# A change to a kernel

A Trainium2 kernel in Tile for eight cores. Each change is traced through the code before it is run; then its result is given, and at the end why.

## The inputs

From the reference program:

~~~python
kernel_name = 'mk_macaron_d1_jaxref_r8_f5131b'
~~~

The reference program's inputs, by name, type and shape, before any split over the cores:

~~~text
L0_attn_hidden_states: bfloat16 [4, 512, 256]
L0_attn_w_qkv: bfloat16 [768, 256]
L0_attn_w_o: bfloat16 [256, 256]
L0_ffn_Wg: bfloat16 [256, 8]
L0_ffn_w1: bfloat16 [8, 256, 1024]
L0_ffn_w2: bfloat16 [8, 1024, 256]
~~~

## The kernel

This version passes the check below.

~~~python
import ml_dtypes
import numpy as np
import concourse.bass as bass
import concourse.tile as tile
from concourse import mybir
from concourse.libnrt import (
    CoreAddress,
    get_dma_mask_from_physical,
    logical_to_physical_core_id,
)
F32 = mybir.dt.float32
BF = mybir.dt.bfloat16
ALU = mybir.AluOpType
AF = mybir.ActivationFunctionType
AX = mybir.AxisListType
E = 8
NS = 88
TS = 7 * NS
PIECES = [(q, min(128, TS - q)) for q in range(0, TS, 128)] + [(TS, NS)]
CAP = 640.0
NEG = -30000.0
def input_shard_spec():
    return {"L0_attn_hidden_states": (("core_a", "core_b"), None, None)}
def _tables():
    p = np.arange(128)
    us = (p[:, None] < p[None, :]).astype(np.float32)
    tri = np.where(p[None, :] <= p[:, None], 0.0, NEG)
    j = np.arange(NS)[None, :]
    bf = np.concatenate(
        [
            np.eye(128),
            1024.0 * np.eye(128) - us,
            tri,
            j - p[:, None],
            j - p[:, None] - 128,
            -np.ones((128, 128)),
            np.ones((128, 128)),
        ],
        axis=1,
    )
    core = np.zeros((8, 128, 44), np.float32)
    for c in range(8):
        b, h = c // 2, c % 2
        own = [4 * b + h, 4 * b + 3 - h]
        glob = [4 * (r // 2) + (r % 2 if t == 0 else 3 - r % 2) for r in range(8) for t in range(2)]
        for t in range(2):
            core[c, :, t * 16 : (t + 1) * 16] = [
                float(g < own[t] and not (t == 1 and g == own[0])) for g in glob
            ]
        core[c, :, 32] = h
        core[c, :, 33] = 1 - h
        core[c, :, 34] = 0.0 if h else NEG
        core[c, :, 35] = NEG if h else 0.0
        core[c, :, 36] = -((p % 32) == 16).astype(np.float32)
        core[c, :, 37] = p
        core[c, :, 38] = p + 128
        core[c, :, 39] = 1e-5
    return bf.astype(ml_dtypes.bfloat16), core
def _route(arm, rank):
    dst = logical_to_physical_core_id(arm.logical - arm.logical % 8 + rank, arm.node_id_4)
    a = CoreAddress.from_physical(dst)
    return dict(pid=a.pnc, routing_id=a.rid, dma_engine_mask=get_dma_mask_from_physical(arm.pa.phys, dst))
def kernel(tc: tile.TileContext, ins: dict, outs: list) -> None:
    nc = tc.nc
    x_d = ins["L0_attn_hidden_states"]
    wqkv_d = ins["L0_attn_w_qkv"]
    wo_d = ins["L0_attn_w_o"]
    wg_d = ins["L0_ffn_Wg"]
    w1_d = ins["L0_ffn_w1"]
    w2_d = ins["L0_ffn_w2"]
    out = outs[0]
    tb_np, core_np = _tables()
    tb_d = nc.inline_tensor(tb_np, name="tb")
    core_d = nc.inline_tensor(core_np, name="coretab")
    V, S, P, G = nc.vector, nc.scalar, nc.tensor, nc.gpsimd
    from contextlib import ExitStack
    with ExitStack() as st:
        const = st.enter_context(tc.sbuf_pool(name="const", bufs=1))
        wk = st.enter_context(tc.sbuf_pool(name="wk", bufs=2))
        ps = st.enter_context(tc.psum_pool(name="ps", bufs=1))
        turns = {}
        def bank(ring, shape, dt):
            k = turns[ring] = turns.get(ring, -1) + 1
            return ps.tile(shape, dt, tag=f"A{ring[k % len(ring)]}", bufs=1, name="pA")
        def pA(shape, dt=F32):
            return bank((0, 1, 2, 3, 4, 5), shape, dt)
        pA6 = pA
        def pM(shape, dt=F32):
            return bank((0, 1, 2), shape, dt)
        def pX(shape, dt=F32):
            return bank((3, 4, 5), shape, dt)
        def pC(shape, dt=F32):
            return ps.tile(shape, dt, tag="C", bufs=2, name="pC")
        fin = [const.tile([128, 8, 256], BF, name=f"fin{t}") for t in range(2)]
        own = [const.tile([128, 256], BF, name=f"own{t}") for t in range(2)]
        cntR = [const.tile([1, 8, 16], F32, name=f"cntR{i}") for i in range(2)]
        recvT = const.tile([128, 2, 256], BF, name="recvT")
        wB = [const.tile([128, 2048], BF, name=f"wB{e}") for e in range(E)]
        cc = st.enter_context(
            tc.collective(
                replica_groups=[list(range(8))],
                shared_outs=[fin[0][:], fin[1][:], cntR[0][:], cntR[1][:], recvT[:]] + [w[:] for w in wB],
                sems=21,
            )
        )
        S.preload_act_table_set("natural_log_exp_and_others")
        pid = nc.sync.partition_id()
        h = pid % 2
        xt = const.tile([128, 2, 256], BF, name="xt")
        nc.sync.dma_start(xt[:, 0, :], x_d[0, bass.ds(h * 128, 128), :])
        nc.sync.dma_start(xt[:, 1, :], x_d[0, bass.ds(384 - h * 128, 128), :])
        tb = const.tile([128, tb_np.shape[1]], BF, name="tb")
        nc.scalar.dma_start(tb[:], tb_d[:, :])
        wg = const.tile([128, 2, E], BF, name="wg")
        nc.scalar.dma_start(wg[:], wg_d[:, :].rearrange("(c p) e -> p c e", p=128))
        ct = const.tile([128, 44], F32, name="ct")
        wA = [const.tile([128, 2048], BF, name=f"wA{e}") for e in range(E)]
        w1 = [[w[e][:, 0:1024].rearrange("p (c f) -> p c f", c=2) for w in (wA, wB)] for e in range(E)]
        w2 = [[w[e][:, 1024:2048].rearrange("p (k d) -> p k d", k=4) for w in (wA, wB)] for e in range(E)]
        wqkv = const.tile([128, 6, 256], BF, name="wqkv")
        wo = const.tile([128, 2, 256], BF, name="wo")
        loads = []
        def load(e):
            loads.append(nc.sync.dma_start(w1[e][0], w1_d[e, :, bass.ds(h * 512, 512)].rearrange("(c p) f -> p c f", p=128)))
            loads.append(nc.sync.dma_start(w2[e][0], w2_d[e, bass.ds(h * 512, 512), :].rearrange("(k p) d -> p k d", p=128)))
        load(0)
        nc.sync.dma_start(ct[:], core_d[bass.ds(pid, 1), :, :].rearrange("o p f -> (o p) f"))
        for e in range(1, E):
            load(e)
        for k in range(6, len(loads)):
            tc.add_manual_dep(
                loads[k].ins,
                loads[k - 3].ins.name,
                mybir.DependencyInfo(mybir.DependencyClass.Sync, mybir.DependencyReason.DATA),
                reason="leave the queues free for the sends",
            )
        def load_attention(after):
            for d in (
                nc.sync.dma_start(wqkv[:], wqkv_d[:, :].rearrange("(a p) f -> p a f", p=128)),
                nc.sync.dma_start(wo[:], wo_d[:, :].rearrange("(a p) f -> p a f", p=128)),
            ):
                tc.add_manual_dep(
                    d.ins,
                    after.ins.name,
                    mybir.DependencyInfo(mybir.DependencyClass.Sync, mybir.DependencyReason.DATA),
                    reason="behind the expert weights",
                )
        def send_weights(es):
            for arm in tc.SwitchCoreId([mybir.EngineType.Pool], n=128):
                rt = _route(arm, (arm.logical % 8) ^ 1)
                parts = [(e, k, slice(k * 1024, (k + 1) * 1024)) for e in es for k in range(2)]
                for e, k, R in parts:
                    cc.remote_dma(wB[e][:, R], wA[e][:, R], remote_sem=cc.sems[5 + 8 * k + e], **rt)
                for e, k, R in parts:
                    cc.wait_inc(cc.sems[5 + 8 * k + e], bin(rt["dma_engine_mask"]).count("1"), acquire=[wB[e][:, R]])
        ident = tb[:, 0:128]
        A0 = tb[:, 128:256]
        tri = tb[:, 256:384]
        iota = [tb[:, 384 + t * NS : 384 + (t + 1) * NS] for t in range(2)]
        iota4 = const.tile([128, 2, NS, 4], BF, name="iota4")
        for t in range(2):
            S.copy(iota4[:, t, :, :], iota[t].unsqueeze(2).to_broadcast([128, NS, 4]))
        o = 384 + 2 * NS
        nones = tb[:, o : o + 128]
        ones = tb[:, o + 128 : o + 256]
        eps = const.tile([128, 1], F32, name="eps")
        own_ = const.tile([128, 2, 1], F32, name="own")
        with tc.manual_schedule(engines={mybir.EngineType.DVE}):
            V.memset(eps[:], 1e-5)
            vown = 1 - nc.vector.partition_id() % 2
            V.memset(own_[:, bass.ds(vown, 1), :], 1.0)
        limit = const.tile([1, 1], F32, name="limit")
        V.memset(limit[:], 256.0 - NS)
        onesf = const.tile([1, 128], F32, name="onesf")
        V.memset(onesf[:], 1.0)
        ncs = const.tile([128, E], F32, name="ncs")
        pcs = pC([128, E])
        for c in range(2):
            P.matmul(pcs[:], lhsT=nones, rhs=wg[:, c, :], start=c == 0, stop=c == 1)
        V.tensor_copy(ncs[:], pcs[:])
        wgc = const.tile([128, 2, E], BF, name="wgc")
        V.scalar_tensor_tensor(wgc[:], ncs[:].unsqueeze(1).to_broadcast([128, 2, E]), 1.0 / 256, wg[:], ALU.mult, ALU.add)
        wogc = const.tile([128, 2, E], BF, name="wogc")
        lgx = const.tile([128, 2, E], F32, name="lgx")
        std1 = const.tile([128, 2], F32, name="std1")
        wqp = const.tile([128, 2, 4, 128], BF, name="wqp")
        wkp = const.tile([128, 2, 4, 128], BF, name="wkp")
        wvT = const.tile([128, 2, 256], BF, name="wvT")
        woT = const.tile([128, 2, 256], BF, name="woT")
        va = const.tile([128, 4, 16, 17], BF, name="va")
        Mp = const.tile([128, 4, 4, 4, 32], BF, name="Mp")
        rep = [const.tile([128, 2, 8], F32, name=f"rep{i}") for i in range(2)]
        V.memset(wqp[:], 0.0)
        for i in range(2):
            V.memset(rep[i][:], 3.0e38)
        V.memset(wkp[:], 0.0)
        V.memset(va[:, :, :, 16:17], 1.0)
        V.memset(Mp[:], 0.0)
        def order(first, then):
            tc.add_manual_dep(
                then.ins,
                first.ins.name,
                mybir.DependencyInfo(mybir.DependencyClass.NoSync, mybir.DependencyReason.DATA),
                reason="program order",
            )
        def warm(n, first=None):
            if n:
                pw = pA([128, 512])
                for _ in range(n):
                    m = P.matmul(pw[:], lhsT=wqp[:, 0, 0, :], rhs=wqp[:, 0, :, :], start=True, stop=True)
                    if first is not None:
                        order(first, m)
        def stats():
            mv = wk.tile([128, 2, 2], F32, name="mv")
            rs = wk.tile([128, 2], F32, name="rs")
            def one(t, src):
                stt = wk.tile([128, 6], F32, name="stt")
                V.bn_stats(stt[:], src)
                V.bn_aggr(mv[:, t, :], stt[:])
                S.activation(rs[:, t : t + 1], mv[:, t, 1:2], AF.Ln, bias=eps)
                S.activation(rs[:, t : t + 1], rs[:, t : t + 1], AF.Exp, scale=-0.5)
            return mv, rs, one
        def normalise(t, src, dst, mv, rs, eng=V):
            return eng.tensor_scalar(dst[:, t, :], src[:, t, :], mv[:, t, 0:1], rs[:, t : t + 1], ALU.subtract, ALU.mult)
        def transpose_tile(t, src, dst, copy):
            pt = pA([128, 2, 128], BF)
            for c in range(2):
                P.transpose(pt[:, c, :], src[:, t, c * 128 : (c + 1) * 128], ident)
            copy(dst[:, :, t * 128 : (t + 1) * 128], pt[:])
        def moe_start():
            xT = wk.tile([128, 2, 256], BF, name="xT")
            plg = pC([128, 2, E])
            lg = wk.tile([128, 2, E], F32, name="lg")
            mv, rs, one = stats()
            plast = [None]
            def tile_(t, xb, src):
                transpose_tile(t, xb, xT, S.copy)
                for c in range(2):
                    plast[0] = P.matmul(plg[:, t, :], lhsT=xT[:, c, t * 128 : (t + 1) * 128], rhs=wg[:, c, :], start=c == 0, stop=c == 1)
                one(t, src)
                V.scalar_tensor_tensor(lg[:, t, :], ncs[:], mv[:, t, 0:1], plg[:, t, :], ALU.mult, ALU.add)
            return lg, mv, rs, tile_, plast
        def select(i, lg):
            mx = wk.tile([128, 2, 8], F32, name="mx")
            lgr = wk.tile([128, 2, E], F32, name="lgr")
            un = wk.tile([128, 2, E], BF, name="un")
            def top2():
                V.tensor_copy(rep[i][:, :, 0:2], mx[:, :, 0:2])
                for t in range(2):
                    V.match_replace(lgr[:, t, :], rep[i][:, t, :], lg[:, t, :], -3.0e38)
                return V.tensor_scalar(un[:], lgr[:], -2.9e38, None, ALU.is_gt)
            return mx, un, top2
        def rank(i, start, hot, fill):
            lg, mv, rs, xn, mx, un = start
            pcum = pA([128, 2, E])
            P.matmul(pcum[:, 0, :], lhsT=A0, rhs=un[:, 0, :], start=True, stop=True)
            P.matmul(pcum[:, 1, :], lhsT=A0, rhs=un[:, 1, :], start=True, stop=False)
            P.matmul(pcum[:, 1, :], lhsT=nones, rhs=un[:, 0, :], start=False, stop=True)
            pcnt = pC([1, 3, E])
            P.matmul(pcnt[:, 0:2, :], lhsT=nones[:, 0:1], rhs=un[:], start=True, stop=True)
            for t in range(2):
                counted = P.matmul(pcnt[:, 2, :], lhsT=nones[:, 0:1], rhs=un[:, t, :], start=t == 0, stop=t == 1)
            hot(counted)
            fill[0]()
            rk = wk.tile([128, 2, E], BF, name="rk")
            V.tensor_copy(rk[:], pcum[:])
            cnt = const.tile([1, 16], F32, name=f"cnt{i}")
            S.activation(cnt[:], pcnt[:, 0:2, :].rearrange("p t e -> p (t e)"), AF.Copy, bias=128.0)
            over = const.tile([1, E + 1], F32, name=f"over{i}")
            S.activation(over[:, 0:E], pcnt[:, 2, :], AF.Relu, bias=limit[:], accum_out=over[:, E : E + 1])
            Gh = wk.tile([128, 2, 2, NS, 4], BF, name="Gh", bufs=1)
            for q in range(2):
                for t in range(2):
                    onehot = V.tensor_tensor(
                        Gh[:, t, q, :, :],
                        iota4[:, t, :, :],
                        rk[:, t, q * 4 : q * 4 + 4].unsqueeze(1).to_broadcast([128, NS, 4]),
                        ALU.is_equal,
                    )
                if q == 0:
                    fill[1]()
            return lg, mx, rs, xn, rk, Gh, cnt, over, onehot
        def moe(i, finish, hooks, ranked, resid=None):
            lg, mx, rs, xn, rk, Gh, cnt, over, onehot = ranked
            flag = nc.values_load(over[:, E : E + 1].bitcast(mybir.dt.int32))
            inc = cc.remote_dma_broadcast_einops(cntR[i][:], cnt[:], remote_sem=cc.sems[i], repeat="R p f -> S p R f")
            cc.wait_inc(cc.sems[i], inc, acquire=[cntR[i][:]])
            W = V if i == 0 else G
            if "sends" in hooks:
                hooks["sends"]()
            xg = wk.tile([128, 2, E, NS], BF, name="xg", bufs=1)
            for q in range(2):
                pg = [pA([128, NS, 4]) for _ in range(2)]
                for t in range(2):
                    for c in range(2):
                        P.matmul(pg[c][:], lhsT=xn[:, t, c * 128 : (c + 1) * 128], rhs=Gh[:, t, q, :, :], start=t == 0, stop=t == 1)
                for c in range(2):
                    (S.copy, V.tensor_copy)[c](xg[:, c, q * 4 : q * 4 + 4, :], pg[c][:].rearrange("p s e -> p e s"))
            ex = wk.tile([128, 2, E], F32, name="ex")
            sm = wk.tile([128, 2], F32, name="sm")
            W.tensor_tensor(ex[:], lg[:], mx[:, :, 0:1].to_broadcast([128, 2, E]), ALU.subtract)
            for t in range(2):
                S.activation(ex[:, t, :], ex[:, t, :], AF.Exp, scale=rs[:, t : t + 1], accum_out=sm[:, t : t + 1])
            gate = wk.tile([128, 2, E], F32, name="gate")
            lpos = wk.tile([128, 2, E], F32, name="lpos")
            gpos = wk.tile([128, 2, E], F32, name="gpos")
            pr = wk.tile([1, 2, E, 16], F32, name="pr")
            def gates():
                order(onehot, V.reciprocal(sm[:], sm[:]))
                W.tensor_tensor(gate[:], ex[:], sm[:].unsqueeze(2).to_broadcast([128, 2, E]), ALU.mult)
                W.tensor_scalar(gate[:], gate[:], 0.5, None, ALU.mult)
                W.tensor_tensor(lpos[:], rk[:], ct[:, 37:39].unsqueeze(2).to_broadcast([128, 2, E]), ALU.add)
                if i:
                    others()
            def others():
                for t in range(2):
                    W.tensor_tensor(
                        pr[:, t, :, :],
                        cntR[i][:].rearrange("o r (t e) -> o e (r t)", e=E),
                        ct[0:1, t * 16 : (t + 1) * 16].unsqueeze(1).to_broadcast([1, E, 16]),
                        ALU.mult,
                    )
            NP = len(PIECES)
            ysb = [wk.tile([128, 256], BF, name=f"ysb{p}", bufs=1) for p in range(NP)]
            GT = wk.tile([128, 2, NP, 128], BF, name="GT", bufs=1)
            yT = wk.tile([128, 2, TS], BF, name="yT", bufs=1)
            hTs = {}
            relu = {}
            def up(e, hf, split=False):
                if hf == 0:
                    hTs[e] = wk.tile([128, 8, NS], BF, name="hT", bufs=3)
                if split:
                    for k in range(2):
                        ph = pA([128, 2, NS])
                        for f in range(2):
                            for c in range(2):
                                P.matmul(ph[:, f, :], lhsT=w1[e][hf][:, c, (k * 2 + f) * 128 : (k * 2 + f + 1) * 128], rhs=xg[:, c, e, :], start=c == 0, stop=c == 1)
                        dst = hTs[e][:, hf * 4 + k * 2 : hf * 4 + k * 2 + 2, :]
                        if k:
                            S.activation(dst, ph[:], AF.Relu)
                        else:
                            V.tensor_scalar(dst, ph[:], 0.0, None, ALU.max)
                    return
                ph = pA([128, 4, NS])
                for f in range(4):
                    for c in range(2):
                        P.matmul(ph[:, f, :], lhsT=w1[e][hf][:, c, f * 128 : f * 128 + 128], rhs=xg[:, c, e, :], start=c == 0, stop=c == 1)
                if hf == 0:
                    relu[e] = S.activation(hTs[e][:, 0:4, :], ph[:], AF.Relu)
                else:
                    V.tensor_scalar(hTs[e][:, 4:8, :], ph[:], 0.0, None, ALU.max)
            def down(e):
                py = pA([128, 2, NS])
                for c in range(2):
                    for f in range(8):
                        P.matmul(py[:, c, :], lhsT=w2[e][f // 4][:, f % 4, c * 128 : (c + 1) * 128], rhs=hTs[e][:, f, :], start=f == 0, stop=f == 7)
                S.copy(yT[:, :, e * NS : (e + 1) * NS], py[:])
            def turn(p):
                q, n = PIECES[p]
                py = pA([128, 2, 128], BF)
                for c in range(2):
                    P.transpose(py[0:n, c, :], yT[:, c, q : q + n], ident)
                V.tensor_copy(ysb[p][0:n, :], py[0:n, :, :].rearrange("s c d -> s (c d)"))
            yl = [None, None]
            def down_last(e, halves=(0, 1)):
                if halves[0] == 0:
                    yl[:] = [pA([NS, 128]) for _ in range(2)]
                for c in range(2):
                    C = slice(c * 128, (c + 1) * 128)
                    for f in range(halves[0] * 4, halves[-1] * 4 + 4):
                        P.matmul(yl[c][:], lhsT=hTs[e][:, f, :], rhs=w2[e][f // 4][:, f % 4, C], start=f == 0, stop=f == 7)
                    if halves[-1] == 1:
                        (S.copy, V.tensor_copy)[c](ysb[NP - 1][0:NS, C], yl[c][:])
            acc = [None, None]
            Gw = wk.tile([128, 2, E, NS], BF, name="Gw", bufs=1)
            def offsets():
                off = wk.tile([1, 16], F32, name="off")
                V.tensor_reduce(off[:], pr[:].rearrange("o t e k -> o (t e) k"), AX.X, ALU.add)
                return off
            def spread(off):
                poff = pA([128, 2, E])
                P.matmul(poff[:].rearrange("p t e -> p (t e)"), lhsT=onesf[:], rhs=off[:], start=True, stop=True)
                return poff
            def weights(poff):
                V.tensor_tensor(gpos[:], poff[:], lpos[:], ALU.add)
                V.scalar_tensor_tensor(gate[:], gpos[:], CAP, gate[:], ALU.is_lt, ALU.mult)
            def gweights(t, q):
                Q = slice(q * 4, q * 4 + 4)
                W.tensor_tensor(Gw[:, t, Q, :], Gh[:, t, q, :, :].rearrange("p s e -> p e s"), gate[:, t, Q].unsqueeze(2).to_broadcast([128, 4, NS]), ALU.mult)
            def gtrans(t, ps_):
                pgt = pA([128, len(ps_), 128], BF)
                G2 = Gw[:, t, :, :].rearrange("p e s -> p (e s)")
                n = 128 if ps_[-1] < NP - 1 else NS
                for j, p in enumerate(ps_):
                    q = PIECES[p][0]
                    P.transpose(pgt[0:n, j, :], G2[:, q : q + n], ident)
                S.copy(GT[0:n, t, ps_[0] : ps_[-1] + 1, :], pgt[0:n, :, :])
            def combine(p):
                n = PIECES[p][1]
                for t in (0, 1) if i else (1, 0):
                    if acc[t] is None:
                        acc[t] = pC([128, 256])
                        if resid is not None:
                            P.matmul(acc[t][:], lhsT=ident, rhs=resid[:, t, :], start=True, stop=False)
                    P.matmul(acc[t][:], lhsT=GT[0:n, t, p, :], rhs=ysb[p][0:n, :], start=p == 0 and resid is None, stop=p == NP - 1)
            def overflow():
                with tc.If(flag > 0):
                    xnT = wk.tile([128, 2, 256], BF, name="xnT", bufs=1)
                    for t in range(2):
                        transpose_tile(t, xn, xnT, S.copy)
                    mk = wk.tile([128, 2, E], F32, name="mk", bufs=1)
                    V.tensor_scalar(mk[:], lpos[:], NS - 0.5, None, ALU.is_gt)
                    V.tensor_tensor(mk[:], mk[:], gate[:], ALU.mult)
                    ov = wk.tile([1, E], F32, name="ov", bufs=1)
                    V.scalar_tensor_tensor(ov[:], iota[0][0:1, 0:E], 1.0 / 1024, over[:, 0:E], ALU.mult, ALU.add)
                    om = wk.tile([1, 8], F32, name="om", bufs=1)
                    oi = wk.tile([1, 8], mybir.dt.uint32, name="oi", bufs=1)
                    V.max(om[:], ov[:])
                    V.max_index(oi[:], om[:], ov[:])
                    og = wk.tile([1, E], F32, name="og", bufs=1)
                    oc = wk.tile([1, 1], F32, name="oc", bufs=1)
                    on = wk.tile([1, 1], mybir.dt.int32, name="on", bufs=1)
                    V.tensor_scalar(og[:], over[:, 0:E], 0.5, None, ALU.is_gt)
                    V.tensor_reduce(oc[:], og[:], AX.X, ALU.add)
                    V.tensor_copy(on[:], oc[:])
                    count = nc.values_load(on[:], min_val=0, max_val=E)
                    with tc.For_i(0, count, 1) as k:
                        e = nc.values_load(
                            oi[:, bass.ds(k, 1)].bitcast(mybir.dt.int32),
                            engines=[mybir.EngineType.SP, mybir.EngineType.DVE],
                            min_val=0,
                            max_val=E - 1,
                        )
                        u1 = wk.tile([128, 2, 1024], BF, name="u1", bufs=1)
                        u2 = wk.tile([128, 8, 256], BF, name="u2", bufs=1)
                        nc.sync.dma_start(u1[:], w1_d[bass.ds(e, 1), :, :].rearrange("o (c p) f -> p (o c) f", p=128))
                        nc.sync.dma_start(u2[:], w2_d[bass.ds(e, 1), :, :].rearrange("o (k p) d -> p (o k) d", p=128))
                        me = wk.tile([128, 2], F32, name="me", bufs=1)
                        V.tensor_copy(me[:].unsqueeze(2), mk[:, :, bass.ds(e, 1)])
                        hO = wk.tile([128, 8, 256], BF, name="hO", bufs=1)
                        for q in range(4):
                            ph = pA([128, 2, 256])
                            for f in range(2):
                                for c in range(2):
                                    P.matmul(ph[:, f, :], lhsT=u1[:, c, (q * 2 + f) * 128 : (q * 2 + f + 1) * 128], rhs=xnT[:, c, :], start=c == 0, stop=c == 1)
                            S.activation(hO[:, q * 2 : q * 2 + 2, :], ph[:], AF.Relu)
                        for t in range(2):
                            py = pA([128, 256])
                            for f in range(8):
                                P.matmul(py[:], lhsT=hO[:, f, t * 128 : (t + 1) * 128], rhs=u2[:, f, :], start=f == 0, stop=f == 7)
                            yO = wk.tile([128, 256], BF, name="yO", bufs=1)
                            S.activation(yO[:], py[:], AF.Copy, scale=me[:, t : t + 1])
                            P.matmul(acc[t][:], lhsT=ident, rhs=yO[:], start=False, stop=True, skip_group_check=True)
            todo = []
            done = [0]
            def turns_(e):
                while done[0] < NP - 1 and PIECES[done[0]][0] + PIECES[done[0]][1] <= e * NS:
                    turn(done[0])
                    todo.append(done[0])
                    done[0] += 1
            def combines(end=NP):
                while todo and todo[0] < end:
                    combine(todo.pop(0))
            if i == 0:
                with tc.manual_schedule(engines={mybir.EngineType.PE, mybir.EngineType.DVE, mybir.EngineType.Activation}):
                    up(0, 0)
                    up(0, 1)
                    for e in range(E - 1):
                        up(e + 1, 0)
                        turns_(e)
                        if e == 0:
                            gates()
                        if e == 3:
                            weights(spread(off))
                            gweights(0, 0)
                        if e == 4:
                            gweights(1, 0)
                            gweights(0, 1)
                        if e == 5:
                            gtrans(0, [0, 1])
                            gtrans(1, [0, 1])
                            gweights(1, 1)
                        if e == 6:
                            gtrans(0, [2, 3, 4])
                            gtrans(1, [2, 3, 4])
                        down(e)
                        if e == 2:
                            others()
                            off = offsets()
                        if e == 5:
                            combines(2)
                        if e < 6:
                            up(e + 1, 1)
                    hooks["late"](relu[7])
                    gtrans(0, [5])
                    gtrans(1, [5])
                    down_last(7, (0,))
                    turns_(7)
                    up(7, 1, split=True)
                    combines()
                    down_last(7, (1,))
            else:
                up(0, 0)
                up(0, 1)
                for e in range(E):
                    if e + 1 < E:
                        up(e + 1, 0)
                        up(e + 1, 1)
                    if e == 0:
                        gates()
                    if e >= 4:
                        combines()
                    turns_(e)
                    if e + 1 < E:
                        down(e)
                    else:
                        down_last(e)
                    if e == 0:
                        weights(spread(offsets()))
                        for q in range(2):
                            for t in range(2):
                                gweights(t, q)
                    if e == 2:
                        gtrans(0, [0, 1])
                        gtrans(1, [0, 1])
                    if e == 3:
                        gtrans(0, [2, 3, 4])
                        gtrans(1, [2, 3, 4])
                        gtrans(0, [5])
                        gtrans(1, [5])
                combines()
            overflow()
            combine(NP - 1)
            for t in range(2):
                finish(t, acc[t])
        def attn_weights(js, late=False, spare=None):
            out_ = []
            for j in js:
                dst = (wqp, wkp, wvT, woT)[j]
                if spare is not None and j == 3:
                    spare.append(pA([128, 512]))
                    pt = spare[0][:, 0:256].bitcast(BF).rearrange("p (c k) -> p c k", c=2)
                else:
                    pt = pA([128, 2, 256], BF)[:]
                for c in range(2):
                    for a in range(2):
                        src = wo[:, a, :] if j == 3 else wqkv[:, j * 2 + a, :]
                        P.transpose(pt[:, c, a * 128 : (a + 1) * 128], src[:, c * 128 : (c + 1) * 128], ident)
                def evac(j=j, dst=dst, pt=pt):
                    if j < 2:
                        dv = dst[:].rearrange("p c g (r j) -> p (c g r) j", j=32)[:, :, 0:16]
                        sv = pt.rearrange("p c (n j) -> p (c n) j", j=16)
                        if j == 0:
                            S.mul(dv, sv, 0.25)
                        else:
                            S.copy(dv, sv)
                    else:
                        S.copy(dst[:], pt)
                if late:
                    out_.append(evac)
                else:
                    evac()
            return out_
        x1 = const.tile([128, 2, 256], F32, name="x1")
        mv1, rs1, one1 = stats()
        acc1 = [None, None]
        def fin1(t, acc):
            acc1[t] = acc
        pool_order = ExitStack()
        pool_order.enter_context(tc.manual_schedule(engines={mybir.EngineType.Pool}))
        send_weights([0])
        start = moe_start()
        lg0, mv0, rs0, tile0, plast0 = start
        for t in range(2):
            tile0(t, xt, xt[:, t, :])
        mx0, un0, top2 = select(0, lg0)
        for t in range(2):
            V.max(mx0[:, t, :], lg0[:, t, :])
        sel = top2()
        xn0 = wk.tile([128, 2, 256], BF, name="xn")
        for t in range(2):
            order(sel, normalise(t, xt, xn0, mv0, rs0))
        warm(3, plast0[0])
        ranked0 = rank(0, (lg0, mv0, rs0, xn0, mx0, un0), lambda m: warm(2, m), (lambda: None,) * 2)
        def sends():
            send_weights(range(1, E))
            pool_order.close()
        moe(0, fin1, {"sends": sends, "late": load_attention}, ranked0, xt)
        xn1 = const.tile([128, 2, 256], BF, name="xn1")
        xn1T = const.tile([128, 2, 256], BF, name="xn1T")
        lo, hi = (0, 1), (2, 3)
        def bias(rs_, pool=None):
            pb = {}
            for r in rs_:
                pb[r] = (pool or pA)([128, 4, 128])
                P.matmul(pb[r][:], lhsT=ident, rhs=tri.unsqueeze(1).to_broadcast([128, 4, 128]), start=True, stop=False, skip_group_check=True)
            return pb
        PDA = {mybir.EngineType.PE, mybir.EngineType.DVE, mybir.EngineType.Activation}
        with tc.manual_schedule(engines=PDA):
            for t in (1, 0):
                one1(t, acc1[t][:])
            turns[(0, 1, 2, 3, 4, 5)] = 5
            evac = attn_weights((0, 1), late=True)
            pw = pA([128, 512])
            def hot(n):
                for _ in range(n):
                    P.matmul(pw[:, 0:256], lhsT=ident, rhs=tb[:, 0:256], start=True, stop=True)
            hot(8)
            for t in (1, 0):
                V.tensor_scalar(xn1[:, t, :], acc1[t][:], mv1[:, t, 0:1], rs1[:, t : t + 1], ALU.subtract, ALU.mult)
            evac[0]()
            transpose_tile(1, xn1, xn1T, S.copy)
            hot(2)
            evac[1]()
            transpose_tile(0, xn1, xn1T, V.tensor_copy)
            for t in (1, 0):
                V.tensor_copy(x1[:, t, :], acc1[t][:])
        for arm in tc.SwitchCoreId([mybir.EngineType.Pool], n=128):
            rt = _route(arm, (arm.logical % 8) ^ 1)
            cc.remote_dma(recvT[:], xn1T[:], remote_sem=cc.sems[2], **rt)
            cc.wait_inc(cc.sems[2], bin(rt["dma_engine_mask"]).count("1"), acquire=[recvT[:]])
        qT = const.tile([128, 4, 256], BF, name="qT")
        kT = const.tile([128, 4, 4, 128], BF, name="kT")
        negone = ct[:, 36:37]
        def kproj(gg, pool):
            pk = pool([128, 2, 256])
            for g2 in range(2):
                for c in range(2):
                    P.matmul(pk[:, g2, :], lhsT=wkp[:, c, gg * 2 + g2, :], rhs=recvT[:, c, :], start=c == 0, stop=c == 1)
            S.activation(kT[:, gg * 2 : gg * 2 + 2, 2:4, :].rearrange("p g t k -> p g (t k)"), pk[:], AF.Identity, bias=negone)
        def vproj(half, pA=pA):
            srcT = xn1T if half == 0 else recvT
            pv = pA([128, 2, 256])
            for t in range(2):
                for c in range(2):
                    P.matmul(pv[:, t, :], lhsT=srcT[:, c, t * 128 : (t + 1) * 128], rhs=wvT[:, c, :], start=c == 0, stop=c == 1)
            S.copy(va[:, half * 2 : half * 2 + 2, :, 0:16], pv[:].rearrange("p t (n j) -> p t n j", j=16))
        def proj(w, t, g0, n):
            p = pA([128, n, 128])
            for g in range(n):
                for c in range(2):
                    P.matmul(p[:, g, :], lhsT=w[:, c, g0 + g, :], rhs=xn1T[:, c, t * 128 : (t + 1) * 128], start=c == 0, stop=c == 1)
            return p
        X_, Y_ = slice(0, 128), slice(128, 256)
        mT = const.tile([128, 4, 4], F32, name="mT")
        qV = const.tile([128, 4, 128], BF, name="qV")
        kV = const.tile([128, 4, 128], BF, name="kV")
        vaV = const.tile([128, 16, 17], BF, name="vaV")
        hp = nc.gpsimd.partition_id() % 2
        vK = 3 - hp
        vQ = (1 - hp) * 128
        def sbank(r, masked, pool=pM):
            if masked:
                return bias((r,), pool)[r]
            return pool([128, 4, 128])
        def run(*jobs, idle=None):
            if idle is not None:
                idle = idle[jobs[0][1] // 2]
            for g in range(4):
                for pb, r, lq, kt_, masked in jobs:
                    R = slice(32 * r, 32 * r + 32)
                    P.matmul(pb[:, g, :], lhsT=lq(R, g), rhs=kt_(R, g), start=not masked, stop=(g == 3) if masked else True, skip_group_check=masked)
                if idle is not None:
                    R = slice(64, 96) if jobs[0][1] < 2 else slice(0, 32)
                    P.matmul(idle.bank[:, 272:400], lhsT=wqp[R, 0, 0, :], rhs=wqp[R, 0, 1, :], start=True, stop=True, skip_group_check=True)
        def top(pb, dst, r):
            V.tensor_reduce(dst(r), pb[:], AX.X, ALU.max)
        def turn_max(n, hot=0, with_=None, whole=False):
            bank_ = pM([128, 512])
            if with_:
                with_(bank_)
            pm = bank_[:, 0:256].bitcast(BF).rearrange("p (g k) -> p g k", g=4)
            for _ in range(hot):
                P.matmul(bank_[:, 288:512], lhsT=wqp[:, 0, 0, :], rhs=wqp[:, 0, :, :].rearrange("p g r -> p (g r)")[:, 0:224], start=True, stop=True, skip_group_check=True)
            for g in range(4):
                P.transpose(pm[:, g, :], Mp[:, n, g, :, :].rearrange("p r j -> p (r j)"), ident)
            return (pm, bank_) if whole else pm
        def qaug(n, pm, src):
            dst = const.tile([128, 4, 128], BF, name=f"qa{n}")
            V.tensor_tensor(dst[:], pm, src, ALU.add)
            return dst
        def xjob(r, kt_, qa):
            return (pX([128, 4, 128]), r, kt_, lambda R, g: qa[R, g, :], False)
        def expo(job, masked):
            PT = wk.tile([128, 4, 128], BF, name="PT", bufs=16)
            S.activation(PT[:], job[0][:], AF.Exp)
            if masked:
                G.affine_select(PT[:], PT[:], pattern=[[0, 4], [1, 128]], compare_op=ALU.is_ge, fill=0.0, base=0, channel_multiplier=-1)
            return PT
        def pv(o, r, *pts):
            for g in range(4):
                hd = 4 * g + r
                for n, (PT, vr) in enumerate(pts):
                    P.matmul(o.o[:, hd, :], lhsT=PT[:, g, :], rhs=vr(hd), start=n == 0, stop=n == len(pts) - 1)
        class Acc:
            def __init__(self, pool=pC):
                self.bank = pool([128, 512])
                self.o = self.bank[:, 0:272].rearrange("p (n j) -> p n j", j=17)
            def hot(self, n):
                for _ in range(n):
                    P.matmul(self.bank[:, 272:512], lhsT=wqp[:, 0, 0, :], rhs=wqp[:, 0, :, :].rearrange("p g r -> p (g r)")[:, 0:240], start=True, stop=True, skip_group_check=True)
        def kt(n):
            return lambda R, g: kT[R, g, n, :]
        def qt(sl):
            return lambda R, g: qT[R, g, sl]
        def vrow(n):
            return lambda hd: va[:, n, hd, :]
        def mdst(n):
            return lambda r: Mp[:, n, :, r, 16]
        kVf = lambda R, g: kV[R, g, :]
        qVf = lambda R, g: qV[R, g, :]
        mY = lambda r: mT[:, :, r]
        oS = const.tile([128, 2, 272], F32, name="oS")
        oS4 = [oS[:, t, :].rearrange("p (n j) -> p n j", j=17) for t in range(2)]
        oW = const.tile([128, 16, 17], F32, name="oW")
        alV = const.tile([128, 1, 4, 4], F32, name="alV")
        mX = const.tile([128, 4, 4], F32, name="mX")
        al = const.tile([128, 4, 4, 4], F32, name="al")
        ET = mybir.EngineType
        def scaled(eng, dst, src, al_):
            eng.tensor_tensor(dst, src, al_.rearrange("p g r -> p (g r)").unsqueeze(2).to_broadcast([128, 16, 17]), ALU.mult)
        vV = lambda hd: vaV[:, hd, :]
        with tc.manual_schedule(engines={ET.PE, ET.DVE, ET.Activation, ET.Pool}):
            pq = proj(wqp, 1, 0, 4)
            S.copy(qT[:, :, Y_], pq[:])
            pk = [proj(wkp, 1, g, 2) for g in (0, 2)]
            V.tensor_scalar(kT[:, 0:2, 1, :], pk[0][:], negone, None, ALU.add)
            S.activation(kT[:, 2:4, 1, :], pk[1][:], AF.Identity, bias=negone)
            pb0 = bias(lo, pC)
            turns[(0, 1, 2, 3, 4, 5)] = 5
            b1 = bias((2,), pA6)
            run(*[(pb0[r], r, qt(Y_), kt(1), True) for r in lo])
            b1.update(bias((3,), pA6))
            pk = proj(wkp, 0, 0, 4)
            S.activation(kT[:, :, 0, :], pk[:], AF.Identity, bias=negone)
            run(*[(b1[r], r, qt(Y_), kt(1), True) for r in hi])
            pq = proj(wqp, 0, 0, 4)
            S.copy(qT[:, :, X_], pq[:])
            b2 = {r: sbank(r, False, pC) for r in lo}
            run(*[(b2[r], r, qt(Y_), kt(0), False) for r in lo])
            G.tensor_scalar(std1[:], mv1[:, :, 1], 1e-5, None, ALU.add)
            G.tensor_tensor(std1[:], std1[:], rs1[:], ALU.mult)
            spare = []
            ev = attn_weights((2, 3), True, spare)
            ev[0]()
            def early(bank_):
                for n in range(2):
                    lx = bank_[:, 256 + n * E : 256 + (n + 1) * E]
                    wx = bank_[:, 256 + (n + 2) * E : 256 + (n + 3) * E]
                    for c in range(2):
                        P.matmul(lx, lhsT=xn1T[:, c, n * 128 : (n + 1) * 128], rhs=wgc[:, c, :], start=c == 0, stop=c == 1, skip_group_check=True)
                    for c in range(2):
                        P.matmul(wx, lhsT=wo[:, c, n * 128 : (n + 1) * 128], rhs=wgc[:, c, :], start=c == 0, stop=c == 1, skip_group_check=True)
            G.tensor_copy(qV[:], qT[:, :, bass.ds(vQ, 128)])
            early(spare[0])
            S.copy(lgx[:].rearrange("p t e -> p (t e)"), spare[0][:, 256 : 256 + 2 * E])
            S.copy(wogc[:].rearrange("p t e -> p (t e)"), spare[0][:, 256 + 2 * E : 256 + 4 * E])
            G.tensor_tensor(lgx[:], lgx[:], std1[:].unsqueeze(2).to_broadcast([128, 2, E]), ALU.mult)
            ev[1]()
            turns[(0, 1, 2, 3, 4, 5)] = 1
            b2.update({r: sbank(r, False, pA6) for r in hi})
            run(*[(b2[r], r, qt(Y_), kt(0), False) for r in hi])
            turns[(0, 1, 2)] = turns[(3, 4, 5)] = 2
            for r in lo:
                top(pb0[r], mdst(1), r)
            for r in hi:
                top(b1[r], mdst(1), r)
            bx = {r: sbank(r, True) for r in lo}
            run(*[(bx[r], r, qt(X_), kt(0), True) for r in lo])
            turns[(0, 1, 2, 3, 4, 5)] = 3
            kproj(0, pA6)
            kproj(1, pA6)
            G.tensor_copy(kV[:].unsqueeze(2), kT[:, :, bass.ds(vK, 1), :])
            for r in range(4):
                top(b2[r], mY, r)
            V.tensor_tensor(Mp[:, 1, :, :, 16], Mp[:, 1, :, :, 16], mT[:], ALU.max)
            pm = turn_max(1)
            bx[2] = sbank(2, True, pC)
            run((bx[2], 2, qt(X_), kt(0), True))
            top(bx[0], mdst(0), 0)
            qaY = qaug(1, pm, qT[:, :, Y_])
            yx, yy, xx, vv, pp = {}, {}, {}, {}, {}
            j = {r: xjob(r, kt(0), qaY) for r in lo}
            run(*j.values())
            for r in lo:
                yx[r] = expo(j[r], False)
            top(bx[1], mdst(0), 1)
            top(bx[2], mdst(0), 2)
            fills = iter([lambda: None, lambda: vproj(0, pC), lambda: vproj(1, lambda shape: v1)] + [lambda n=n: oY.hot(n) for n in (0, 0, 0, 0, 1, 1)])
            idle = None
            def step(r, sb, lq, kS, masked, dst, kX, qa, xmask, res):
                jx = xjob(r ^ 1, kX, qa)
                run((sb, r, lq, kS, masked), jx, idle=idle)
                res[r ^ 1] = expo(jx, xmask)
                next(fills)()
                return lambda: top(sb, dst, r)
            step(3, sbank(3, True), qt(X_), kt(0), True, mdst(0), kt(0), qaY, False, yx)()
            t_ = step(2, sbank(2, False), qVf, kVf, False, mdst(2), kt(0), qaY, False, yx)
            v1 = pC([128, 2, 256])
            oY = Acc()
            pm = turn_max(0)
            t_()
            qaX = qaug(0, pm, qT[:, :, X_])
            step(0, sbank(0, False), qVf, kVf, False, mdst(2), kt(1), qaY, True, yy)()
            oX = Acc()
            idle = (oY, oX)
            step(1, sbank(1, False), qVf, kVf, False, mdst(2), kt(1), qaY, True, yy)()
            step(3, sbank(3, False), qVf, kVf, False, mdst(2), kt(1), qaY, True, yy)()
            t2 = step(2, sbank(2, False), qt(Y_), kt(2), False, mY, kt(1), qaY, True, yy)
            t0 = step(0, sbank(0, False), qt(Y_), kt(2), False, mY, kt(0), qaX, True, xx)
            pm = turn_max(2)
            t2()
            G.tensor_copy(vaV[:].unsqueeze(1), va[:, bass.ds(vK, 1), :, :])
            qaV = qaug(2, pm, qV[:])
            t0()
            pv(oY, 1, (yx[1], vrow(0)), (yy[1], vrow(1)))
            step(1, sbank(1, False), qt(Y_), kt(2), False, mY, kt(0), qaX, True, xx)()
            vjob = lambda r, pool: (pool([128, 4, 128]), r, kVf, lambda R, g: qaV[R, g, :], False)
            jv = vjob(2, pX)
            run(jv)
            vv[2] = expo(jv, False)
            step(3, sbank(3, False), qt(Y_), kt(2), False, mY, kt(0), qaX, True, xx)()
            pv(oY, 0, (yx[0], vrow(0)), (yy[0], vrow(1)))
            V.tensor_tensor(mT[:], mT[:], Mp[:, 1, :, :, 16], ALU.max)
            V.scalar_tensor_tensor(Mp[:, 3, :, :, 16], Mp[:, 2, :, :, 16], ct[:, 35:36], mT[:], ALU.add, ALU.max)
            def pair(rs_, kX, qa, res, idle, pools=(pX, pX)):
                j = {r: (pool([128, 4, 128]), r, kX, lambda R, g: qa[R, g, :], False) for r, pool in zip(rs_, pools)}
                run(*j.values(), idle=idle)
                for r in rs_:
                    res[r] = expo(j[r], False)
            jx, jv = xjob(3, kt(0), qaX), vjob(0, pM)
            run(jx, jv)
            xx[3] = expo(jx, True)
            vv[0] = expo(jv, False)
            jv, j3 = vjob(1, pX), vjob(3, pM)
            run(jv, j3)
            vv[1] = expo(jv, False)
            pv(oY, 2, (yx[2], vrow(0)), (yy[2], vrow(1)))
            pm = turn_max(3)
            pv(oY, 3, (yx[3], vrow(0)), (yy[3], vrow(1)))
            oY.hot(1)
            V.scalar_tensor_tensor(mX[:], Mp[:, 2, :, :, 16], ct[:, 34:35], Mp[:, 0, :, :, 16], ALU.add, ALU.max)
            V.tensor_tensor(al[:, 1, :, :], Mp[:, 1, :, :, 16], Mp[:, 3, :, :, 16], ALU.subtract)
            V.tensor_tensor(al[:, 0, :, :], Mp[:, 0, :, :, 16], mX[:], ALU.subtract)
            V.scalar_tensor_tensor(al[:, 2, :, :], Mp[:, 2, :, :, 16], ct[:, 34:35], mX[:], ALU.add, ALU.subtract)
            qaP = qaug(3, pm, qT[:, :, Y_])
            V.scalar_tensor_tensor(al[:, 3, :, :], Mp[:, 2, :, :, 16], ct[:, 35:36], Mp[:, 3, :, :, 16], ALU.add, ALU.subtract)
            vv[3] = expo(j3, False)
            S.activation(al[:], al[:], AF.Exp)
            oV = Acc(pM)
            oP = Acc(pM)
            for r in (1, 0):
                pv(oX, r, (xx[r], vrow(0)))
            oX.hot(1)
            pair(lo, kt(2), qaP, pp, None)
            for r in (2, 3):
                pv(oX, r, (xx[r], vrow(0)))
            pair(hi, kt(2), qaP, pp, None, (pX, pM))
            for r in (2, 0, 1, 3):
                pv(oV, r, (vv[r], vV))
            oP.hot(2)
            scaled(V, oS4[1], oY.o, al[:, 1, :, :])
            scaled(V, oS4[0], oX.o, al[:, 0, :, :])
            V.tensor_tensor(alV[:, 0, :, :], al[:, 2, :, :], al[:, 3, :, :], ALU.add)
            scaled(V, oW[:], oV.o, alV[:, 0, :, :])
            V.tensor_tensor(
                oS[:, bass.ds(vown, 1), :], oS[:, bass.ds(vown, 1), :], oW[:].rearrange("p n j -> p (n j)").unsqueeze(1), ALU.add
            )
            for r in range(4):
                pv(oP, r, (pp[r], vrow(2)))
                if r < 3:
                    oP.hot(2)
            attn = const.tile([128, 2, 256], BF, name="attn")
            rc = const.tile([128, 2, 16], F32, name="rc")
            attnT = const.tile([128, 2, 256], BF, name="attnT")
            x2 = const.tile([128, 2, 256], F32, name="x2")
            x2b = const.tile([128, 2, 256], BF, name="x2b")
            mv2, rs2, one2 = stats()
            lg2 = wk.tile([128, 2, E], F32, name="lg")
            xn2 = wk.tile([128, 2, 256], BF, name="xn")
            mx2, un2, top2 = select(1, lg2)
            pos, plg = [None, None], [None, None]
            def attend(t):
                V.reciprocal(rc[:, t, :], oS4[t][:, :, 16])
                V.tensor_tensor(
                    attn[:, t, :].rearrange("p (n j) -> p n j", j=16), oS4[t][:, :, 0:16], rc[:, t, :].unsqueeze(2).to_broadcast([128, 16, 16]), ALU.mult
                )
                transpose_tile(t, attn, attnT, S.copy)
            def project(t):
                plg[t] = pC([128, E])
                pos[t] = pA([128, 256])
                for c in range(2):
                    P.matmul(plg[t][:], lhsT=attnT[:, c, t * 128 : (t + 1) * 128], rhs=wogc[:, c, :], start=c == 0, stop=c == 1)
                for c in range(2):
                    m = P.matmul(pos[t][:], lhsT=attnT[:, c, t * 128 : (t + 1) * 128], rhs=woT[:, c, :], start=c == 0, stop=c == 1)
                return m
            def logits2(t):
                V.tensor_tensor(lg2[:, t, :], plg[t][:], lgx[:, t, :], ALU.add)
            def residual(t):
                V.tensor_tensor(x2b[:, t, :], pos[t][:], x1[:, t, :], ALU.add)
                one2(t, x2b[:, t, :])
            turns[(0, 1, 2, 3, 4, 5)] = 2
            idle = pA([128, 512])
            def hot(n):
                for _ in range(n):
                    P.matmul(idle[:, 0:240], lhsT=wqp[:, 0, 0, :], rhs=wqp[:, 0, :, :].rearrange("p g r -> p (g r)")[:, 0:240], start=True, stop=True)
            hot(3)
            attend(0)
            hot(4)
            project(0)
            V.tensor_tensor(oS4[1], oP.o, oS4[1], ALU.add)
            hot(1)
            attend(1)
            logits2(0)
            hot(3)
            project(1)
            V.max(mx2[:, 0, :], lg2[:, 0, :])
            residual(0)
            logits2(1)
            V.max(mx2[:, 1, :], lg2[:, 1, :])
            V.tensor_tensor(x2b[:, 1, :], pos[1][:], x1[:, 1, :], ALU.add)
            top2()
            hot(8)
            def fill0():
                one2(1, x2b[:, 1, :])
                normalise(0, x2b, xn2, mv2, rs2, G)
            ranked2 = rank(1, (lg2, mv2, rs2, xn2, mx2, un2), lambda m: hot(5), (fill0, lambda: normalise(1, x2b, xn2, mv2, rs2)))
        for t in range(2):
            S.copy(x2[:, t, :], pos[t][:])
            G.tensor_tensor(x2[:, t, :], x2[:, t, :], x1[:, t, :], ALU.add)
        for t in range(2):
            G.memset(fin[t][:, 1:8, :], 0.0)
        def fin2(t, acc):
            V.tensor_tensor(own[t][:], acc[:], x2[:, t, :], ALU.add)
            for arm in tc.SwitchCoreId([mybir.EngineType.Pool], n=128):
                r = arm.logical % 8
                if r:
                    cc.remote_dma(fin[t][:, r, :], own[t][:], remote_sem=cc.sems[3 + t], **_route(arm, 0))
                else:
                    tot = 0
                    for q in range(1, 8):
                        src = logical_to_physical_core_id(arm.logical + q, arm.node_id_4)
                        tot += bin(get_dma_mask_from_physical(src, arm.pa.phys)).count("1")
                    cc.wait_inc(cc.sems[3 + t], tot, acquire=[fin[t][:, 1:8, :]])
        moe(1, fin2, {}, ranked2)
        ov = out[:, :, :].rearrange("b (t p) d -> p b t d", p=128)
        with tc.manual_schedule(engines={mybir.EngineType.SP}):
            with tc.If(pid == 0):
                for t in range(2):
                    nc.sync.dma_start(ov[:, 0, 3 * t, :], own[t][:])
                for t in range(2):
                    for hh in range(2):
                        tt = hh if t == 0 else 3 - hh
                        nc.sync.dma_start(ov[:, 1 - hh :, tt, :], fin[t][:, 2 - hh :: 2, :])
~~~

## The check

Each version is built for the chip and then run in the instruction-level simulator with its race detector on. The run must end, and the outputs must be finite and agree with the reference within bounds. A version can fail by a data race, a semaphore race, a deadlock, NaN or inf, wrong values, a read of memory that it has not written, or a refusal by the build. The simulator fills memory that was never written with NaN and refuses most reads of bytes that still belong to an earlier tile. Tile gives a tile its slot at its first write; tiles of one tag take their slots in the order in which the code first writes them, while other ready work may be reordered; a deadlock over slots is found when the kernel is built.

## Change 1, to the kernel above

~~~diff
--- before.py
+++ after.py
@@ -786,7 +786,7 @@
                 yx[r] = expo(j[r], False)
             top(bx[1], mdst(0), 1)
             top(bx[2], mdst(0), 2)
-            fills = iter([lambda: None, lambda: vproj(0, pC), lambda: vproj(1, lambda shape: v1)] + [lambda n=n: oY.hot(n) for n in (0, 0, 0, 0, 1, 1)])
+            fills = iter([lambda: None, lambda: vproj(0, pC), lambda: vproj(1, lambda shape: v1)] + [lambda n=n: oY.hot(n) for n in (1, 0, 0, 0, 1, 1)])
             idle = None
             def step(r, sb, lq, kS, masked, dst, kX, qa, xmask, res):
                 jx = xjob(r ^ 1, kX, qa)
@@ -802,10 +802,11 @@
             t_()
             qaX = qaug(0, pm, qT[:, :, X_])
             step(0, sbank(0, False), qVf, kVf, False, mdst(2), kt(1), qaY, True, yy)()
+            idle = (None, oY)
+            step(1, sbank(1, False), qVf, kVf, False, mdst(2), kt(1), qaY, True, yy)()
+            step(3, sbank(3, False), qVf, kVf, False, mdst(2), kt(1), qaY, True, yy)()
             oX = Acc()
             idle = (oY, oX)
-            step(1, sbank(1, False), qVf, kVf, False, mdst(2), kt(1), qaY, True, yy)()
-            step(3, sbank(3, False), qVf, kVf, False, mdst(2), kt(1), qaY, True, yy)()
             t2 = step(2, sbank(2, False), qt(Y_), kt(2), False, mY, kt(1), qaY, True, yy)
             t0 = step(0, sbank(0, False), qt(Y_), kt(2), False, mY, kt(0), qaX, True, xx)
             pm = turn_max(2)
~~~

### Trace

1. Hunk 1 changes the fourth entry of `fills` from `oY.hot(0)` to `oY.hot(1)`: one extra full-row matmul into columns 272:512 of `oY.bank`. Hunk 2 delays `oX = Acc()` (tag C, two slots) past the steps with r = 1 and r = 3, and gives those two steps `idle = (None, oY)` instead of `(oY, oX)`.

2. Count of fills. The nine `step` calls run in the order r = 3, 2, 0, 1, 3, 2, 0, 1, 3 (s1 to s9). Entry 0 is empty, s2 takes `vproj(0, pC)`, s3 takes `vproj(1, ...)` into `v1`, and s4 to s9 take hot counts 1, 0, 0, 0, 1, 1. There are nine entries, so `next(fills)` never runs dry. `oY` exists before s4.

3. Does `None` break `run`? `idle = idle[jobs[0][1] // 2]`: s4 has r = 1, index 0, giving `None`, and `if idle is not None` skips the filler. s5 has r = 3, index 1, giving `oY`. From s6 the pair is `(oY, oX)`: s6 (r = 2) uses `oX`, s7 (r = 0) and s8 (r = 1) use `oY`, s9 (r = 3) uses `oX`.

4. Slots of tag C. First writes go `bx[2]`, then the `vproj(0)` tile, `v1` in the fill of s3, `oY` in the fill of s4 (`hot(1)`), and `oX` in s6's run. With two slots: a, b, a, b, a. `oY` waits for the `S.copy` of `vproj(0)`, and `oX` for the `S.copy` of `v1`. Both copies are issued earlier on Activation, so there is no cycle. `oX` is first written later than before, and `pv(oX, ...)` comes later still.

5. Do the fillers damage `oY.o`? They write 272:400 or 272:512; `oY.o` is 0:272. Each uses `start=True`, which clears written-bits across the bank, not data. `pv` finishes each head's pair of matmuls back to back on PE, and no filler stands inside a pair. `wqp` was filled by `V.memset` and `evac[0]`, so operands are finite. Values hold.

6. Which rows of the array write `oY.bank`? The filler picks `R = slice(64, 96) if jobs[0][1] < 2 else slice(0, 32)`. Under the old pair, r < 2 always met `oY` (rows 64:96) and r >= 2 always met `oX` (rows 0:32): one 32-row tile per bank. Now s5 writes `oY` with rows 0:32, and s7 writes the same columns with rows 64:96.

7. Is that pair ordered? The Trainium skill's PSUM page says different row tiles may not access one PSUM bank at the same time and that software must keep them apart; the quadrants also match, since both outputs cover all 128 partitions. Tile gives two TensorE instructions queue order only, which does not suffice across row tiles.

8. PE's work between s5's last filler and s7's first: s5's fill is `hot(0)`, so nothing. s6 issues rows 64:96 (r = 2), 96:128 (jx, r = 3) and 0:32 (into `oX`); its fill is `hot(0)`. s7 issues rows 0:32, 32:64, then 64:96 into `oY`. No full-row matmul intervenes; the new `hot(1)` stands before s5, and `pv(oY, 1, ...)` after s7.

9. Semaphore waits in that span. The M ring gives s4 bank 1, s5 bank 2, s6 bank 0, s7 bank 1; s7's `sb` therefore waits for the `top` of s4. The X ring gives s4 bank 5, s5 bank 3, s6 bank 4, s7 bank 5; its `jx` waits for the `expo` of s4. `qaX` predates s4. Nobody reads the filler columns, and these waits are for readers of s4's banks, so neither of them proves that s5's filler has finished.

10. Counter-argument: the Trainium skill's TensorE page reports matmuls starting and finishing in program order. s6's fillers reuse rows 0:32, so s5's filler should be through the array before s7 begins. On that account the actual overlap is doubtful, but it rests on measured timing rather than on a wait. A checker that orders row tiles only by a shared tile or a semaphore finds nothing joining rows 0:32 of s5 to rows 64:96 of s7.

11. Weighing: counts, slots, values and initialisation close. The one open place is `oY.bank`, written from two row tiles with no wait between that covers s5's filler. The forecast is a PSUM bank conflict reported between the fillers of s5 and s7, with real doubt because in-order matmuls may be accepted as ordering.

Verdict before the run: it fails with a data race (chance of passing: 45 in 100).

### Result

The version failed with a data race.

~~~text
concourse.bass_interp.WorkerRaceCondition: Worker process crashed during simulation: 1 (exit code 1), 2 (exit code 1), 3 (exit code 1), 4 (exit code 1), 5 (exit code 1), 6 (exit code 1), 7 (exit code 1), 8 (exit code 1)
Worker 1 raised bass_rust.PsumBankConflict: PSUM bank conflict (core 0): PE WRITE(pC_5459) and the earlier PE WRITE(pC_5459) both use PSUM bank 0, partitions 0-31, and nothing orders them: the earlier instruction is PE instruction #1041 and engine PE is only synchronized with PE instructions through #1015. PSUM collision: two Tensor Engine matmuls from different row tiles (stationary operands at SBUF partitions 0 and 64, tiling mode 32x128) write the same PSUM bank quadrant (partitions 0-127 and 0-127) without ordering. The PE array runs different row tiles of one tiling mode concurrently; on  [cut]
Prior Instruction I-5515 :  PE Matmult out=[dt.float32@pC_5459_set+272:[[512, 128], [1, 128]]] in=[dt.bfloat16@wqp_185_set+128:[[1024, 32], [1, 128]], dt.bfloat16@wqp_185_set:[[1024, 32], [1, 128]]] start_tensor_calc=True stop_tensor_calc=True tile_size=(32, 128) tile_position=(0, 0) ldweights=False  layer=timed_kernel
Current Instruction I-5542 :  PE Matmult out=[dt.float32@pC_5459_set+272:[[512, 128], [1, 128]]] in=[dt.bfloat16@wqp_185_set+65664:[[1024, 32], [1, 128]], dt.bfloat16@wqp_185_set+65536:[[1024, 32], [1, 128]]] start_tensor_calc=True stop_tensor_calc=True tile_size=(32, 128) tile_position=(64, 0) ldweights=False  layer=timed_kernel
Prior Instruction Traceback:
File "kernel.py", line 807, in kernel
step(3, sbank(3, False), qVf, kVf, False, mdst(2), kt(1), qaY, True, yy)()
File "kernel.py", line 793, in step
run((sb, r, lq, kS, masked), jx, idle=idle)
File "kernel.py", line 665, in run
P.matmul(idle.bank[:, 272:400], lhsT=wqp[R, 0, 0, :], r
~~~

## Trying a fix

Steps 6 to 8 found it: I-5515 (PE #1041, row tile 0, line 807, r = 3) and I-5542 (row tile 64) both write pC_5459, `oY.bank`, at column 272. `idle = (None, oY)` set it off. Tying the filler's rows to its accumulator serves every `run` call.

~~~diff
--- before.py
+++ after.py
@@ -662,5 +662,5 @@
                     P.matmul(pb[:, g, :], lhsT=lq(R, g), rhs=kt_(R, g), start=not masked, stop=(g == 3) if masked else True, skip_group_check=masked)
                 if idle is not None:
-                    R = slice(64, 96) if jobs[0][1] < 2 else slice(0, 32)
+                    R = slice(64, 96) if idle is oY else slice(0, 32)
                     P.matmul(idle.bank[:, 272:400], lhsT=wqp[R, 0, 0, :], rhs=wqp[R, 0, 1, :], start=True, stop=True, skip_group_check=True)
         def top(pb, dst, r):
~~~

Every 32-row filler into `oY.bank` now uses rows 64:96, and every one into `oX.bank` rows 0:32; only the step with r = 3 before `oX` changes. There `jx` uses rows 64:96 too, but writes another bank from the same row tile in queue order. `oY` is bound before any call with a filler. The remaining risk is the early full-row `hot(1)` ahead of these fillers, a mix the passing kernel already had around `pv(oY, 1, ...)`. Chance of passing: 91 in 100.

The patched version passed the check.

The run confirms that with `oY.bank`'s partial-row fillers all on rows 64:96 the check passes; nothing was run on a chip. The patch cures the fault and keeps the early `hot(1)` and the late `oX`. It gives up the free row tile in the `step(3, ...)` before `oX`: filler and `jx` now share rows 64:96. `idle = (oY, None)` for the two earlier steps is another place, untried, without that step's filler.

## Why change 1 failed

The rule is in the message and the Trainium skill's PSUM page: different row tiles of one tiling mode must not write one bank quadrant unordered. Before the change, `(oY, oX)` covered both moved steps, so the partial-row fillers of each bank came from one row tile. Fourteen matmuls stand between the last row-0 filler into `oY.bank` and the first row-64 one into it, so actual overlap on a chip is unclear.

The trace in hindsight. The forecast was right, and steps 6 to 8 decided it. The bank rings in step 9 recount correctly (M: 1, 2, 0, 1; X: 5, 3, 4, 5), as do the nine fills. Step 10 left open how the checker treats in-order completion; the result settles that it was not accepted as ordering here.

To carry over. When a change redirects a partial-row matmul to another PSUM bank, list the row tile of every write to the same quadrants of that bank and look for something that orders each pair of different row tiles of one tiling mode; PE queue order alone did not satisfy the checker.
